# A change to a kernel

A Trainium2 kernel in raw Bass. Each change is traced through the code before it is run; then its result is given, and at the end why.

## The inputs

From the reference program:

~~~python
kernel_name = 'mk_gnn_ffn_d2_gnn_r16_1f936d'
~~~

The reference program's inputs, by name, type and shape:

~~~text
x: float32 [625, 512]
src: int32 [20000]
dst: int32 [20000]
L0_gnn_W_conv: float32 [512, 128]
L0_gnn_b_conv: float32 [128]
L0_gnn_W_lin: float32 [128, 512]
L0_gnn_b_lin: float32 [512]
L0_ffn_Wa: float32 [3, 160, 160]
L0_ffn_ba: float32 [3, 160]
L0_ffn_Ws: float32 [3, 160, 160]
L0_ffn_bs: float32 [3, 160]
L1_gnn_W: float32 [3, 512, 512]
L1_gnn_b: float32 [3, 512]
L1_ffn_Wr: float32 [15, 512]
L1_ffn_br: float32 [15]
L1_ffn_W1: float32 [16, 512, 2048]
L1_ffn_b1: float32 [16, 2048]
L1_ffn_W2: float32 [16, 2048, 512]
L1_ffn_b2: float32 [16, 512]
~~~

## The kernel

This version passes the check below. Parts that the changes do not touch are left out, as marked.

~~~python
from contextlib import ExitStack
import numpy as np
import concourse.bass as bass
from concourse import mybir
F32 = mybir.dt.float32
BF16 = mybir.dt.bfloat16
F16 = mybir.dt.float16
I32 = mybir.dt.int32
U32 = mybir.dt.uint32
ALU = mybir.AluOpType
ACT = mybir.ActivationFunctionType
AX = mybir.AxisListType
N_NODES, DIM, N_EDGES = 625, 512, 20000
NCH = 5
NC = N_NODES // NCH
KD = DIM // 128
HALF = (N_NODES + 1) // 2
NPAD = 2 * HALF
HALVES = ((0, HALF), (HALF, N_NODES))
EPS = 1e-5
RING = 4
GROUP = RING * NC
EG = N_EDGES // GROUP
DW = NC + 1
ACT_D = 2
GE = 160
GM, GT = 128, GE - 128
CASES = 4
NT = CASES + 1
NF = 5
RESULT = 100
NE, HID = 16, 2048
MH = HID // 128
SA, SB_ = 64, 32
SLOTS = SA + SB_
MORE = (N_NODES - 1) // SLOTS
MAX_PAIRS = NE // 2 + -(-MORE // 2)
TAB = 2 * MAX_PAIRS
ROUND = 12582912.0
def build(nc, x, src, dst, Wconv, bconv, Wlin, blin, Wa, ba, Ws, bs, Wg, bg, Wr, br, W1, b1, W2, b2, out):
    ctx = ExitStack()
    with ctx:
        ctx.enter_context(nc.allow_non_contiguous_dma(reason="small bias columns"))
        def sb(name, shape, dt=F32):
            return ctx.enter_context(nc.sbuf_tensor(name, shape, dt))
        def sem(name):
            return ctx.enter_context(nc.semaphore(name))
        w1_sb = [sb(f"w1_{b}", [128, KD, HID]) for b in range(2)]
        w2_sb = [sb(f"w2_{b}", [128, MH, DIM]) for b in range(2)]
        xs = sb("xs", [128, NCH, DIM])
        xn = sb("xn", [128, NCH, DIM])
        XT = sb("XT", [128, 4 * NPAD])
        H = sb("H", [128, NCH * DIM])
        FB = sb("FB", [128, 4 * NPAD])
        C = sb("C", [128, NCH, NPAD])
        G = sb("G", [128, KD * DIM])
# ... lines 57 to 62 left out
        iota = sb("iota", [128, NPAD], F16)
        rev = sb("rev", [128, NCH, 64], F16)
        stats = sb("stats", [128, NCH, 6])
        mv = sb("mv", [128, NCH, 2])
        rstd = sb("rstd", [128, NCH])
# ... lines 68 to 77 left out
        gidx = sb("gidx", [128, NCH], U32)
        ranges = sb("ranges", [1, 3, NCH], I32)
        tab = sb("tab", [1, TAB], I32)
        npairs_t = sb("npairs_t", [1, 1], I32)
# ... lines 82 to 84 left out
        P = ctx.enter_context(nc.psum_tensor("P", [128, 8, 512], F32))
        sqd = H[:, 1504:1504 + (ACT_D * DW + 1) // 2].bitcast(BF16)[:, 0:ACT_D * DW].rearrange("p (r n) -> p r n", r=ACT_D)
        assert RING * HALF + RING * DW // 2 <= 1504
        S = H[:, 0:RING * HALF].bitcast(BF16).rearrange("p (r n) -> p r n", r=RING)
        D = H[:, RING * HALF:RING * HALF + RING * DW // 2].bitcast(BF16).rearrange("p (r n) -> p r n", r=RING)
# ... lines 90 to 111 left out
        def ffn_features(layer, t):
            if t < CASES:
                return (FB if layer else XT)[:, t * N_NODES:(t + 1) * N_NODES]
            return H[:, layer * N_NODES:(layer + 1) * N_NODES]
        def ffn_group(g):
            layer, h, t = g // (2 * NT), g // NT % 2, g % NT
            return (layer, t) + HALVES[h]
        bg2_b = FB[:, 0:DIM]
        wr_nat = XT[0:15, 1280:1280 + DIM]
        h_sb = H[:, 0:3 * DIM].rearrange("p (t n) -> p t n", t=3)
        xT = [H[:, 1536 + b * KD * SLOTS:1536 + (b + 1) * KD * SLOTS].rearrange("p (k s) -> p k s", k=KD) for b in range(2)]
        hT = FB[:, 0:MH * SLOTS].rearrange("p (m s) -> p m s", m=MH)
        xr = [XT[0:SLOTS, b * DIM:(b + 1) * DIM] for b in range(2)]
        y_sb = [XT[:, 1024 + b * 384:1024 + (b + 1) * 384] for b in range(2)]
        b1_nat = G[:, 0:256].rearrange("p (h n) -> p h n", h=2)
        b1T = G[:, 256:512]
        bT = [G[:, 512 + b * MH:512 + (b + 1) * MH] for b in range(2)]
        b2g = C[0:NC, :, 0:DIM]
        x_dram = nc.dram_tensor("x_rows", [(TAB + 1) * SLOTS, DIM], F32, kind="Internal").ap()
        y_dram = nc.dram_tensor("y_rows", [TAB * SLOTS, DIM], F32, kind="Internal").ap()
        def sv(at, *dims):
            n = int(np.prod(dims))
            v = small[:, at:at + n]
            names = " ".join(f"d{i}" for i in range(len(dims)))
            if len(dims) > 1:
                v = v.rearrange(f"p ({names}) -> p {names}", **{f"d{i}": d for i, d in enumerate(dims)})
            return v
# ... lines 139 to 149 left out
        s_dve = sem("dve_chain")
        s_var, s_std, s_ln = sem("var_ready"), sem("std_ready"), sem("layernorm_ready")
# ... lines 152 to 156 left out
        s_blk, s_h0s = sem("block_counted"), sem("h0_scaled")
        s_sq, s_dis, s_disc, s_A = (sem(n) for n in ("sqrt_degree_ready", "dis_ready", "dis_col", "adjacency_ready"))
        s_dcp = sem("dis_col_product")
        s_agg0, s_agg0c, s_lin, s_x1 = sem("agg0_ready"), sem("agg0_copied"), sem("lin_ready"), sem("x1_ready")
        s_feat, s_fT, s_fTc, s_wmid, s_wmidc = (sem(n) for n in ("feat_ready", "featT", "featT_copied", "wmid_T", "wmid_copied"))
        s_fm, s_fd, s_fa, s_y3 = sem("ffn_mm"), sem("ffn_dve_copied"), sem("ffn_act_copied"), sem("ffn_out_ready")
        s_y3c, s_wint = sem("ffn_out_copied"), sem("win_tail_copied")
        s_xsum = sem("x1_plus_norm")
        s_gh, s_ghc, s_ga, s_gac, s_x3 = (sem(n) for n in ("gnn_h", "gnn_h_copied", "gnn_agg", "gnn_agg_copied", "x3_ready"))
        s_wrT, s_wrTc, s_lg, s_oh, s_rank, s_table = (sem(n) for n in ("wr_T", "wr_T_copied", "logits", "onehot16", "ranks", "table_ready"))
        s_scat, s_b2g, s_b1, s_b1T, s_b1Tc, s_x3b = (sem(n) for n in
            ("rows_scattered", "b2_gathered", "b1_in", "b1_transposed", "b1_copied", "x3_plus_b2"))
        s_xT, s_xTc = sem("tile_transposed"), sem("tile_copied")
        s_h, s_hc, s_hT, s_gelu, s_l2 = (sem(n) for n in ("hidden_bank", "hidden_copied", "hidden_transposed", "gelu_done", "expert_out"))
        s_bTc, s_ycp, s_w1u = sem("tile_bias_copied"), sem("y_copied"), sem("w1_rows_used")
        s_yst = [sem(f"y_stored{b}") for b in range(2)]
        s_gat, s_fin, s_out, s_stored = [sem(f"y_gathered{c}") for c in range(NCH)], sem("final_ready"), sem("out_stored"), sem("all_tiles_stored")
        block = ctx.enter_context(nc.Block())
        def rows16(n):
            return ((0, n // 16 * 16), (n // 16 * 16, n))
        n_zero, n_ffnw = [0], [0]
        @block.sync
        def _(sp):
            for i, e in enumerate((src, dst)):
                sp.dma_start(ei[:, i, :], e.rearrange("(g e) -> g e", e=GROUP)).then_inc(s_edges, 16)
            xv = x.rearrange("(c p) d -> p c d", p=NC)
            for a, b in rows16(NC):
                sp.dma_start(xs[a:b, :, :], xv[a:b]).then_inc(s_x, 16)
            sp.dma_start(wconv, Wconv.rearrange("(k p) n -> p k n", p=128)).then_inc(s_wconv, 16)
            sp.wait_ge(s_zero, 1)
            blk = SLOTS * NCH
            for rows, first in ((x_dram, 0), (y_dram, NE * SLOTS)):
                for at in range(first, rows.shape[0], blk):
                    k = min(blk, rows.shape[0] - at) // SLOTS
                    sp.dma_start(rows[at:at + k * SLOTS, :].rearrange("(p c) n -> p c n", p=SLOTS), xn[0:SLOTS, 0:k, :]).then_inc(s_yz, 16)
                    n_zero[0] += 16
            sp.dma_start(bconv_c[:, :], bconv.rearrange("(p a) -> p a", a=1)).then_inc(s_cols, 16)
            for l in range(2):
                sp.dma_start(bg_c[:, l, :], bg[l, :].rearrange("(k p) -> p k", p=128)).then_inc(s_cols, 16)
            sp.dma_start(br_b[0:NC, :], br.rearrange("(a n) -> a n", a=1).to_broadcast([NC, 15])).then_inc(s_cols, 16)
            for q, (w, b) in enumerate(((Wa, ba), (Ws, bs))):
                loads = [(wnat[:, q, :], w[1, 0:GM, 0:GM]),
# ... lines 199 to 229 left out
            sp.wait_ge(s_blk, NCH)
            sp.dma_start(blin_b[0:NC, :], blin.rearrange("(a n) -> a n", a=1).to_broadcast([NC, DIM])).then_inc(s_blin, 16)
            sp.wait_ge(s_h0, 2)
            sp.dma_start(wlin, Wlin).then_inc(s_wlin, 16)
            sp.wait_ge(s_y3, 3)
            for l in range(3):
# ... lines 236 to 238 left out
                if l == 0:
                    sp.dma_start(bg2_b[0:NC, :], bg[2:3, :].to_broadcast([NC, DIM])).then_inc(s_bg2, 16)
            sp.wait_ge(s_gh, NCH * 3)
            sp.dma_start(b1_nat, b1.rearrange("e (m p) -> (e m) p", p=128).rearrange("(h r) p -> r h p", h=2)).then_inc(s_b1, 16)
            def load_rows(b, i):
                sp.dma_start(xr[b], x_dram[bass.ds(i * SLOTS, SLOTS), :]).then_inc(s_xr[b], 16)
            sp.wait_ge(s_scat, 16 * NCH)
            load_rows(0, 0)
            load_rows(1, 1)
            sp.wait_ge(s_xT, 1)
            load_rows(0, 2)
            pairs = sp.value_load(npairs_t[0:1, 0:1], min_val=NE // 2, max_val=MAX_PAIRS)
            with sp.Fori(0, pairs - 1) as p:
                for b in range(2):
                    done = 2 * p + b + 1
                    e = sp.value_load(tab[0:1, bass.ds(done + 1, 1)], min_val=0, max_val=NE - 1)
                    for k in range(KD):
                        if k < KD - 1:
                            sp.wait_ge(s_w1u, (done - 1) * (KD - 1) + k + 1)
                        else:
                            sp.wait_ge(s_h, done * 3)
                        sp.dma_start(w1_sb[b][:, k, :], W1[bass.ds(e, 1), k * 128:(k + 1) * 128, :].rearrange("a p n -> (a p) n")).then_inc(s_w1[b], 16)
                    sp.wait_ge(s_xT, done + 1)
                    load_rows(1 - b, done + 2)
                    for q in range(4):
                        sp.wait_ge(s_l2, 4 * (done - 1) + q + 1)
                        sp.dma_start(w2_sb[b][:, 4 * q:4 * q + 4, :],
                                     W2[bass.ds(e, 1), q * DIM:(q + 1) * DIM, :].rearrange("a (m p) n -> p (a m) n", p=128)).then_inc(s_w2[b][q], 16)
            for c in range(NCH):
                sp.wait_ge(s_fin, c + 1)
                for i, (a, b) in enumerate(rows16(NC)):
                    sp.dma_start(out[c * NC + a:c * NC + b, :], xs[a:b, c, :]).then_inc(s_out, 16)
            sp.wait_ge(s_out, 16 * 2 * NCH)
        @block.gpsimd
        def _(pool):
            n = [0]
            def link(ins):
                n[0] += 1
                ins.then_inc(s_pool, 1)
                pool.wait_ge(s_pool, n[0])
            nc.gpsimd.iota(iota_i[:, :], pattern=[[1, NPAD]], base=0, channel_multiplier=0).then_inc(s_iota, 1)
            nc.gpsimd.iota(rev_i, pattern=[[0, NCH * 4], [-1, 16]], base=16, channel_multiplier=0).then_inc(s_rev, 1)
            nc.gpsimd.memset(wnat[:, 4, :], 0.0)
            nc.gpsimd.memset(w3_T[:, :, :], 0.0)
            nc.gpsimd.memset(xn[:, :, :], 0.0).then_inc(s_zero, 1)
            link(nc.gpsimd.memset(ident[:, :], 0.0))
            nc.gpsimd.affine_select(out=ident[:, :], in_=ident[:, :], compare_op=ALU.not_equal, fill=1.0, base=0,
                                    pattern=[[-1, 128]], channel_multiplier=1).then_inc(s_ident, 1)
            nc.gpsimd.iota(thr_i[:, :], pattern=[[SLOTS, 16]], base=SLOTS, channel_multiplier=0).then_inc(s_iota, 1)
            nc.gpsimd.memset(ones[:, :], 1.0).then_inc(s_ones, 1)
            link(nc.gpsimd.memset(ones16[:, :], 1.0))
            nc.gpsimd.affine_select(out=tri16[:, :], in_=ones16[:, :], compare_op=ALU.is_gt, fill=0.0, base=0,
                                    pattern=[[1, 128]], channel_multiplier=-1).then_inc(s_ones, 1)
            link(nc.gpsimd.memset(loops[:, :], 0.0))
            nc.gpsimd.affine_select(out=ident16, in_=ident16, compare_op=ALU.not_equal, fill=1.0, base=0,
                                    pattern=[[-1, NC]], channel_multiplier=1).then_inc(s_loops, 1)
            nc.gpsimd.memset(G[:, 1024:1024 + 4 * GE], 0.0).then_inc(s_winz, 1)
            pool.wait_ge(s_blin, 16)
            pool.wait_ge(s_ln, 1)
            nc.gpsimd.tensor_tensor(xs[0:NC, :, :], xs[0:NC, :, :],
                                    blin_b[0:NC, :].unsqueeze(1).to_broadcast([NC, NCH, DIM]), ALU.add).then_inc(s_xb, 1)
            pool.wait_ge(s_ln, 2)
            nc.gpsimd.tensor_tensor(xs[0:NC, :, :], xs[0:NC, :, :], xn[0:NC, :, :], ALU.add).then_inc(s_xsum, 1)
            pool.wait_ge(s_table, 1)
            for c in range(NCH):
                nc.gpsimd.indirect_dma_start(out=x_dram[:, :], out_offset=bass.IndirectOffsetOnAxis(ap=gidx[0:NC, c:c + 1], axis=0),
                                             in_=xn[0:NC, c, :], in_offset=None).then_inc(s_scat, 16)
            for c in range(NCH):
                nc.gpsimd.indirect_dma_start(out=b2g[:, c, :], out_offset=None, in_=b2,
                                             in_offset=bass.IndirectOffsetOnAxis(ap=lidx[0:NC, c:c + 1], axis=0)).then_inc(s_b2g, 16)
            pool.wait_ge(s_b2g, 16 * NCH)
            nc.gpsimd.tensor_tensor(xs[0:NC, :, :], xs[0:NC, :, :], b2g, ALU.add).then_inc(s_x3b, 1)
            pairs = pool.value_load(npairs_t[0:1, 0:1], min_val=NE // 2, max_val=MAX_PAIRS)
            for b in range(2):
                pool.wait_ge(s_yst[b], 96 * pairs + 96)
            pool.sem_inc(s_stored, 1)
            pool.wait_ge(s_stored, 1)
            for c in range(NCH):
                nc.gpsimd.indirect_dma_start(out=xn[0:NC, c, :], out_offset=None, in_=y_dram[:, :],
                                             in_offset=bass.IndirectOffsetOnAxis(ap=gidx[0:NC, c:c + 1], axis=0)).then_inc(s_gat[c], 16)
            for c in range(NCH):
                pool.wait_ge(s_gat[c], 16)
        @block.scalar
        def _(act):
            ln_no = [0]
            def sqrt_var():
                ln_no[0] += 1
                act.wait_ge(s_var, ln_no[0])
                nc.scalar.activation(rstd[0:NC, :], rstd[0:NC, :], ACT.Sqrt).then_inc(s_std, 1)
            tp_no = [0]
            def copy_chunk(c, bank):
                tp_no[0] += 1
                act.wait_ge(s_tp, tp_no[0])
                nc.scalar.activation(XTn[:, :, c * NC:(c + 1) * NC], P[:, bank, 0:KD * NC].rearrange("p (k n) -> p k n", k=KD),
                                     ACT.Copy).then_inc(s_tpc, 1)
            def copy_transposed():
                for c in range(NCH):
                    copy_chunk(c, c)
# ... lines 337 to 356 left out
            for t in range(NCH):
                if t < NCH - 1:
                    target_onehots(t + 1)
                act.wait_ge(s_blk, t + 1)
                nc.scalar.activation(dis_r[0:NC, t * NC:(t + 1) * NC], P[0:NC, 2 * (t % 3) + 1, NC:2 * NC], ACT.Sqrt).then_inc(s_sq, 1)
                if t == 0:
                    act.wait_ge(s_wmid, 1)
# ... lines 364 to 388 left out
            for l in range(2):
                for g in range(2 * KD):
                    m, (a, b) = g // 2, HALVES[g % 2]
                    act.wait_ge(s_ga, l * (2 * KD) + g + 1)
                    nc.scalar.activation(XTn[:, m, a:b], P[:, (5 + g) % 8, 0:b - a], ACT.Relu,
                                         bias=bg_c[:, l, m:m + 1]).then_inc(s_gac, 1)
            sqrt_var()
            copy_transposed()
            act.sem_inc(s_ycp, 1)
            for b in range(2):
                act.sem_inc(s_yst[b], 96)
            act.wait_ge(s_table, 1)
            pairs = act.value_load(npairs_t[0:1, 0:1], min_val=NE // 2, max_val=MAX_PAIRS)
            with act.Fori(0, pairs) as p:
                for b in range(2):
                    i = 2 * p + b
                    act.wait_ge(s_bTc, i + 1)
# ... lines 406 to 412 left out
                    act.wait_ge(s_hT, 3 * i + 3)
                    for m in range(MH):
                        g = nc.scalar.activation(hT[:, m, SA:SLOTS], P[:, 0, m * SB_:(m + 1) * SB_], ACT.Gelu, bias=bT[b][:, m:m + 1])
                        if m % 4 == 3:
                            g.then_inc(s_gelu, 1)
                    act.wait_ge(s_l2, 4 * i + 4)
                    act.wait_ge(s_yst[b], 96 * p + 96)
                    nc.scalar.activation(y_sb[b][:, 256:384], P[:, 5, 0:128], ACT.Copy)
                    nc.scalar.activation(y_sb[b][:, 0:256], P[:, 7, 0:256], ACT.Copy).then_inc(s_ycp, 1)
                    act.wait_ge(s_ycp, i + 2)
                    for g in range(2):
                        act.dma_start(y_dram[bass.ds(i * SLOTS, SA), g * 256:(g + 1) * 256], y_sb[b][g * SA:(g + 1) * SA, 0:256]).then_inc(s_yst[b], 16)
                    for g in range(4):
                        act.dma_start(y_dram[bass.ds(i * SLOTS + SA, SB_), g * 128:(g + 1) * 128], y_sb[b][g * SB_:(g + 1) * SB_, 256:384]).then_inc(s_yst[b], 16)
        @block.tensor
        def _(pe):
            pe.wait_ge(s_ident, 1)
            pe.wait_ge(s_er, 1)
            for i in range(2):
                for j in range(RING):
# ... lines 433 to 436 left out
            for i in range(2):
                mm = nc.tensor.matmul(P[0:1, 7, i * EG:(i + 1) * EG], stats[0:EG, 0, i:i + 1], ident[0:EG, 0:EG], start=True, stop=True)
            mm.then_inc(s_mmrow, 1)
            pe.wait_ge(s_ones, 2)
            pe.wait_ge(s_loops, 1)
            pe.wait_ge(s_range, 1)
            def count_block(t):
                b0 = 2 * (t % 3)
                odd = t % 2
                if t >= 3:
                    pe.wait_ge(s_A, t - 2)
                length = pe.value_load(ranges[0:1, 1, t:t + 1], min_val=1, max_val=EG)
                base = pe.value_load(ranges[0:1, 2, t:t + 1], min_val=0, max_val=NCH * EG)
                nc.tensor.matmul(P[0:NC, b0, 0:4 * NC], ident16, loops[0:NC, 0:4 * NC], start=True, stop=False, skip_group_check=True)
                nc.tensor.matmul(P[0:NC, b0 + 1, 0:2 * NC], ident16, loops[0:NC, 0:2 * NC], start=True, stop=False, skip_group_check=True)
                with pe.Fori(0, length) as u:
                    for j in range(RING):
                        pe.wait_ge(s_onehot, (base + u) * RING + j + 1)
                        if j < ACT_D:
                            pe.wait_ge(s_dhot, (base + u) * ACT_D + ACT_D + j + 1)
                        hot = D[0:NC, j, odd:odd + NC]
                        for m in range(NCH):
                            nc.tensor.matmul(P[0:NC, b0 + m // 4, (m % 4) * NC:(m % 4 + 1) * NC], S[0:NC, j, m * NC:(m + 1) * NC], hot,
                                             start=False, stop=False, skip_group_check=True)
                        nc.tensor.matmul(P[0:NC, b0 + 1, NC:2 * NC], ones16[0:NC, 0:NC], hot,
                                         start=False, stop=False, skip_group_check=True).then_inc(s_used, 1)
                nc.tensor.matmul(P[0:NC, b0 + 1, NC:2 * NC], ones16[0:NC, 0:NC], ident16, start=False, stop=False, skip_group_check=True)
                w = GROUP - t * NC
                nc.tensor.matmul(P[0:NC, b0, 0:4 * NC], ident16, loops[0:NC, w:w + 4 * NC], start=False, stop=True, skip_group_check=True)
                nc.tensor.matmul(P[0:NC, b0 + 1, 0:2 * NC], ident16, loops[0:NC, w + 4 * NC:w + 6 * NC],
                                 start=False, stop=True, skip_group_check=True).then_inc(s_blk, 1)
            def transpose_chunk(c, bank):
                for k in range(KD):
                    t = nc.tensor.transpose(P[:, bank, k * NC:(k + 1) * NC], xn[0:NC, c, k * 128:(k + 1) * 128], ident[0:NC, 0:NC])
                t.then_inc(s_tp, 1)
            def conv_chunk(c, bank, at):
                pe.wait_ge(s_tpc, c + 1)
                for k in range(KD):
                    mm = nc.tensor.matmul(P[0:NC, bank, at:at + 128], XTn[:, k, c * NC:(c + 1) * NC],
                                          wconv[:, k, :], start=(k == 0), stop=(k == KD - 1))
                if c >= 3:
                    mm.then_inc(s_h0, 1)
            count_block(0)
            pe.wait_ge(s_ffnw, n_ffnw[0])
# ... lines 481 to 483 left out
                nc.tensor.transpose(P[:, bank, at:at + 128], wnat[:, k, :], ident[:, :])
            for k in range(KD):
                t = nc.tensor.transpose(P[:, 7, k * 15:(k + 1) * 15], wr_nat[:, k * 128:(k + 1) * 128], ident[0:15, 0:15])
            t.then_inc(s_wmid, 1)
            count_block(1)
            pe.wait_ge(s_wmidc, 3)
            pe.wait_ge(s_ln, 1)
            pe.wait_ge(s_wconv, 16)
            transpose_chunk(0, 6)
            for t in range(2, NCH):
                count_block(t)
                conv_chunk(t - 2, 7, (t - 2) * 128)
                transpose_chunk(t - 1, 6)
            pe.wait_ge(s_A, 4)
            transpose_chunk(4, 0)
            conv_chunk(3, 7, 3 * 128)
            conv_chunk(4, 1, 0)
            ln_no = [1]
            def transpose_norm():
                ln_no[0] += 1
                pe.wait_ge(s_ln, ln_no[0])
                for c in range(NCH):
                    transpose_chunk(c, c)
            pe.wait_ge(s_dis, NCH)
            for c in range(NCH):
                mm = nc.tensor.matmul(P[0:NC, 5, 400 + c:401 + c], dis_r[0:1, c * NC:(c + 1) * NC], ones[0:1, 0:1], start=True, stop=True)
            mm.then_inc(s_dcp, 1)
            pe.wait_ge(s_h0s, 1)
            pe.wait_ge(s_A, NCH)
            for c in range(NCH):
                for i, (a, b) in enumerate(HALVES):
                    mm = nc.tensor.matmul(P[:, 2 + i, 0:b - a], h0[0:NC, c, :], C[0:NC, c, a:b], start=(c == 0), stop=(c == NCH - 1))
                    if c == NCH - 1:
                        mm.then_inc(s_agg0, 1)
            pe.wait_ge(s_agg0c, 2)
            pe.wait_ge(s_wlin, 16)
# ... lines 520 to 530 left out
            for g in range(4 * NT):
# ... lines 532 to 546 left out
                else:
                    nc.tensor.matmul(bank, wmid[:, 4, :], ffn_features(0, CASES)[:, a:b], start=True, stop=False, skip_group_check=True)
                    for c in range(CASES):
                        mm = nc.tensor.matmul(P[c * GT:(c + 1) * GT, g % 8, 0:b - a], wmid[:, 3, c * GT:(c + 1) * GT],
                                              ffn_features(0, c)[:, a:b], start=False, stop=True, skip_group_check=True)
                mm.then_inc(s_fm, 1)
            for h, (a, b) in enumerate(HALVES):
                done = 2 * NT + (h + 1) * NT
# ... lines 555 to 567 left out
            def gnn_h(l):
                pe.wait_ge(s_gw, 16 * (l + 1))
                for c in range(NCH):
                    for k in range(KD):
                        mm = nc.tensor.matmul(P[0:NC, c, :], XTn[:, k, c * NC:(c + 1) * NC], Gw[:, k, :], start=(k == 0), stop=(k == KD - 1))
                    mm.then_inc(s_gh, 1)
            pe.wait_ge(s_tpc, 2 * NCH)
            with pe.Fori(0, 2) as l:
                gnn_h(l)
                pe.wait_ge(s_ghc, l * NCH + NCH)
                for g in range(2 * KD):
                    m, (a, b) = g // 2, HALVES[g % 2]
                    for c in range(NCH):
                        mm = nc.tensor.matmul(P[:, (5 + g) % 8, 0:b - a], Hn[0:NC, c, m * 128:(m + 1) * 128], C[0:NC, c, a:b],
                                              start=(c == 0), stop=(c == NCH - 1))
                    mm.then_inc(s_ga, 1)
                pe.wait_ge(s_gac, l * (2 * KD) + 2 * KD)
            gnn_h(2)
            pe.wait_ge(s_ghc, 3 * NCH)
            for t in range(NCH):
                for c in range(NCH):
                    mm = nc.tensor.matmul(P[0:NC, (5 + t) % 8, :], C[0:NC, c, t * NC:(t + 1) * NC], Hn[0:NC, c, :],
                                          start=(c == 0), stop=(c == NCH - 1))
                mm.then_inc(s_ga, 1)
            pe.wait_ge(s_x3, NCH)
            transpose_norm()
            for c in range(NCH):
                pe.wait_ge(s_tpc, 2 * NCH + c + 1)
                for k in range(KD):
                    mm = nc.tensor.matmul(P[0:NC, 7, c * 15:(c + 1) * 15], XTn[:, k, c * NC:(c + 1) * NC], wr_T[:, k, :],
                                          start=(k == 0), stop=(k == KD - 1))
            mm.then_inc(s_lg, 1)
            pe.wait_ge(s_oh, 1)
            for c in range(NCH):
# ... lines 602 to 604 left out
            for c in range(NCH):
                mm = nc.tensor.matmul(P[0:NC, 6, 128:128 + NE], ones16[0:NC, 0:NC], oh16[0:NC, c, :], start=(c == 0), stop=(c == NCH - 1))
            mm.then_inc(s_rank, 1)
            pe.wait_ge(s_b1, 16)
            for h in range(2):
                t = nc.tensor.transpose(P[:, 5, h * 128:(h + 1) * 128], b1_nat[:, h, :], ident[:, :])
            t.then_inc(s_b1T, 1)
            def transpose_rows(use, b):
                pe.wait_ge(s_xr[b], 16 * use)
                for k in range(KD):
                    t = nc.tensor.transpose(P[:, 6, k * SLOTS:(k + 1) * SLOTS], xr[b][:, k * 128:(k + 1) * 128], ident[0:SLOTS, 0:SLOTS])
                t.then_inc(s_xT, 1)
            pe.wait_ge(s_table, 1)
            transpose_rows(1, 0)
            pairs = pe.value_load(npairs_t[0:1, 0:1], min_val=NE // 2, max_val=MAX_PAIRS)
            with pe.Fori(0, pairs) as p:
                for b in range(2):
                    i = 2 * p + b
                    pe.wait_ge(s_xTc, i + 1)
                    pe.wait_ge(s_w1[b], 16 * KD * (p + 1))
                    w1a = w1_sb[b][:, :, :].rearrange("p k (h j g n) -> p k h g j n", h=2, j=4, g=2)
                    for rd in range(2):
                        for k in range(KD):
                            for g in range(2):
                                mm = nc.tensor.matmul(P[g * SA:(g + 1) * SA, rd, :], xT[b][:, k, 0:SA], w1a[:, k, rd, g],
                                                      start=(k == 0), stop=(k == KD - 1))
                        mm.then_inc(s_h, 1)
                    w1b = w1_sb[b][:, :, :].rearrange("p k (j r n) -> p k r j n", j=4, r=4)
                    for k in range(KD):
# ... lines 634 to 637 left out
                                t = nc.tensor.transpose(P[:, 3 + rd, j * 128:(j + 1) * 128], h_sb[:, rd, j * 128:(j + 1) * 128], ident[:, :])
                            t.then_inc(s_hT, 1)
                        for g in range(4):
                            mm = nc.tensor.matmul(P[g * SB_:(g + 1) * SB_, 2, :], xT[b][:, k, SA:SLOTS], w1b[:, k, g],
                                                  start=(k == 0), stop=(k == KD - 1))
                        mm.then_inc(s_h if k == KD - 1 else s_w1u, 1)
                    transpose_rows(p + 1 + b, 1 - b)
                    def second_a(q):
                        pe.wait_ge(s_w2[b][q], 16 * (p + 1))
                        pe.wait_ge(s_gelu, 8 * i + q + 1)
                        for m in range(4 * q, 4 * q + 4):
                            for g in range(2):
                                nc.tensor.matmul(P[g * SA:(g + 1) * SA, 7, 0:256], hT[:, m, 0:SA], w2_sb[b][:, m, g * 256:(g + 1) * 256],
                                                 start=(m == 0), stop=(m == MH - 1))
                    def second_b(q):
                        pe.wait_ge(s_gelu, 8 * i + 4 + q + 1)
                        for m in range(4 * q, 4 * q + 4):
                            for g in range(4):
                                mm = nc.tensor.matmul(P[g * SB_:(g + 1) * SB_, 5, 0:128], hT[:, m, SA:SLOTS], w2_sb[b][:, m, g * 128:(g + 1) * 128],
                                                      start=(m == 0), stop=(m == MH - 1))
                        mm.then_inc(s_l2, 1)
                    pe.wait_ge(s_ycp, i + 1)
                    second_a(0)
# ... lines 661 to 671 left out
        def _(dve):
            n = [0]
            def link(ins):
                n[0] += 1
                ins.then_inc(s_dve, 1)
                dve.wait_ge(s_dve, n[0])
# ... lines 678 to 681 left out
            nc.vector.tensor_reduce(stats[0:EG, 0, 0:1], er[:, 1, :], AX.X, ALU.min)
            nc.vector.tensor_reduce(stats[0:EG, 0, 1:2], er[:, 1, :], AX.X, ALU.max).then_inc(s_mm, 1)
            dve.wait_ge(s_iota, 2)
            nc.vector.tensor_copy(thr[:, :], thr_i[:, :])
# ... lines 686 to 712 left out
            nc.vector.tensor_copy(ranges[0:1, 1, :], cnt)
            tt(ranges[0:1, 2, :], cum5, cnt, ALU.subtract).then_inc(s_range, 1)
            dve.wait_ge(s_range, 1)
            dve.sem_inc(s_used, RING)
            dve.sem_inc(s_dhot, ACT_D)
            def onehots(t):
                lo_g = dve.value_load(ranges[0:1, 0, t:t + 1], min_val=0, max_val=EG - 1)
                length = dve.value_load(ranges[0:1, 1, t:t + 1], min_val=1, max_val=EG)
                base = dve.value_load(ranges[0:1, 2, t:t + 1], min_val=0, max_val=NCH * EG)
                even = t * NC - t % 2
                with dve.Fori(0, length) as u:
                    for j in range(RING):
                        dve.wait_ge(s_used, (base + u) * RING + j + 1)
                        hot = ts(S[0:NC, j, :], iota[0:NC, :], ef[0:NC, 0, j, bass.ds(lo_g + u, 1)], None, ALU.is_equal)
                        if j >= ACT_D:
                            hot = ts(D[0:NC, j, :], iota[0:NC, even:even + DW], ef[0:NC, 1, j, bass.ds(lo_g + u, 1)], None, ALU.is_equal)
                        hot.then_inc(s_onehot, 1)
            def scale_block(t):
                cols = slice(t * NC, (t + 1) * NC)
                row = dis_r[0:NC, cols]
                dve.wait_ge(s_sq, t + 1)
                nc.vector.reciprocal(row, row).then_inc(s_dis, 1)
                dve.wait_ge(s_dis, t + 1)
                b0 = 2 * (t % 3)
                tt(C[0:NC, 0:4, cols], P[0:NC, b0, 0:4 * NC].rearrange("p (m n) -> p m n", m=4),
                   row.unsqueeze(1).to_broadcast([NC, 4, NC]), ALU.mult)
                tt(C[0:NC, 4, cols], P[0:NC, b0 + 1, 0:NC], row, ALU.mult).then_inc(s_A, 1)
            ln_no = [0]
            def norm(chunk_ready=None):
                for c in range(NCH):
                    if chunk_ready:
                        chunk_ready(c)
                    last = nc.vector.bn_stats(stats[0:NC, c, :], xs[0:NC, c, :])
                link(last)
                for c in range(NCH):
                    last = nc.vector.bn_aggr(mv[0:NC, c, :], stats[0:NC, c, :])
                link(last)
                ts(rstd[0:NC, :], mv[0:NC, :, 1], EPS, None, ALU.add).then_inc(s_var, 1)
                ln_no[0] += 1
                dve.wait_ge(s_std, ln_no[0])
                link(nc.vector.reciprocal(rstd[0:NC, :], rstd[0:NC, :]))
                for c in range(NCH):
                    last = ts(xn[0:NC, c, :], xs[0:NC, c, :], mv[0:NC, c, 0:1], rstd[0:NC, c:c + 1], ALU.subtract, ALU.mult)
                last.then_inc(s_ln, 1)
            onehots(0)
            dve.wait_ge(s_x, 32)
            dve.wait_ge(s_yz, n_zero[0])
            norm()
            for t in range(1, NCH):
                onehots(t)
# ... lines 763 to 767 left out
            dve.wait_ge(s_h0c, 2)
            tt(h0[0:NC], h0[0:NC], dis_c[0:NC, :].unsqueeze(2).to_broadcast([NC, NCH, 128]), ALU.mult).then_inc(s_h0s, 1)
            dve.wait_ge(s_xb, 1)
            def x1_chunk(c):
                dve.wait_ge(s_lin, c + 1)
                tt(xs[0:NC, c, :], xs[0:NC, c, :], P[0:NC, c, :], ALU.add).then_inc(s_x1, 1)
                dve.wait_ge(s_x1, c + 1)
            norm(x1_chunk)
            dve.wait_ge(s_ln, 2)
            dve.wait_ge(s_win, 16 * 20)
            nc.vector.tensor_copy(win_tail[0:2 * NF], win[0:2 * NF, :, GM:GE]).then_inc(s_wint, 1)
            gt, mx, t1 = sv(0, NCH, 64), sv(320, 4 * NCH), sv(340, 4 * NCH)
            m3, madd, msub, act2, nadd = sv(380, NCH, 3), sv(400, NCH), sv(405, NCH), sv(410, NCH), sv(415, NCH)
            stt(gt[0:NC], xn[0:NC, :, 16:80], 0.5, rev[0:NC, :, :], ALU.is_gt, ALU.mult)
            ts(m3[0:NC], xn[0:NC, :, 0:3], 0.5, None, ALU.is_gt)
# ... lines 783 to 786 left out
            stt(feat[0:NC, :, 0:2, :].rearrange("p c f s -> p c (f s)"), mx[0:NC, :].rearrange("p (c g) -> p c g", g=4), 0.0,
                t1[0:NC, :].rearrange("p (c g) -> p c g", g=4), ALU.is_gt, ALU.mult).then_inc(s_feat, 1)
            link(tt(madd[0:NC, :], m3[0:NC, :, 0], m3[0:NC, :, 1], ALU.mult))
            link(tt(nadd[0:NC, :], m3[0:NC, :, 0], madd[0:NC, :], ALU.subtract))
# ... lines 791 to 803 left out
            dve.wait_ge(s_y3, 1)
            ts(y3T[:, 0:HALF], P[0:2 * CASES, 4, 0:HALF], b3_c[:, 0:1], None, ALU.add).then_inc(s_y3c, 1)
            dve.wait_ge(s_y3, 3)
            y3 = P[0:NC, 6, 0:2 * CASES * NCH].rearrange("p (c n) -> p c n", c=NCH)
# ... lines 808 to 823 left out
            with dve.Fori(0, 3) as l:
                for c in range(NCH):
                    dve.wait_ge(s_gh, l * NCH + c + 1)
                    ts(Hn[0:NC, c, :], P[0:NC, c, :], dis_c[0:NC, c:c + 1], None, ALU.mult).then_inc(s_ghc, 1)
            dve.wait_ge(s_bg2, 16)
            def x3_chunk(c):
                dve.wait_ge(s_ga, 4 * KD + c + 1)
                link(tt(xn[0:NC, c, :], P[0:NC, (5 + c) % 8, :], bg2_b[0:NC, :], ALU.add))
                stt(xs[0:NC, c, :], xn[0:NC, c, :], 0.0, xs[0:NC, c, :], ALU.max, ALU.add).then_inc(s_x3, 1)
                dve.wait_ge(s_x3, c + 1)
            norm(x3_chunk)
            bits = sv(0, NCH, 15)
            level = [None, sv(80, NCH, 2), sv(90, NCH, 4), sv(110, NCH, 8), leaf]
            dve.wait_ge(s_lg, 1)
            dve.wait_ge(s_cols, 16 * 4)
            link(tt(bits[0:NC], P[0:NC, 7, 0:NCH * 15].rearrange("p (c n) -> p c n", n=15),
                    br_b[0:NC, :].unsqueeze(1).to_broadcast([NC, NCH, 15]), ALU.add))
# ... lines 841 to 862 left out
            def picked(to, values):
                link(tt(pick[0:NC], leaf[0:NC], values, ALU.mult))
                link(nc.vector.tensor_reduce(to[0:NC, :], pick[0:NC], AX.X, ALU.add))
            picked(rk, P[0:NC, 6, 0:NCH * NE].rearrange("p (c e) -> p c e", e=NE))
            picked(ce, cumx[0:NC, :].unsqueeze(1).to_broadcast([NC, NCH, NE]))
            picked(le, iota[0:NC, 0:NE].unsqueeze(1).to_broadcast([NC, NCH, NE]))
            link(tt(ce[0:NC, :], ce[0:NC, :], le[0:NC, :], ALU.subtract))
            link(stt(ge[0:NC, :], rk[0:NC, :], float(SLOTS), ce[0:NC, :], ALU.is_ge, ALU.mult))
            link(tt(ge[0:NC, :], ge[0:NC, :], le[0:NC, :], ALU.add))
            nc.vector.tensor_copy(lidx[0:NC, :], le[0:NC, :])
            stt(gidx[0:NC, :], ge[0:NC, :], float(SLOTS), rk[0:NC, :], ALU.mult, ALU.add)
            nc.vector.tensor_copy(eid[0:1, 0:NE], iota[0:1, 0:NE])
            link(tt(cmpq[0:1], cum[0:1, :].unsqueeze(1).to_broadcast([1, TAB - NE, NE]),
                    iota[0:1, 0:TAB - NE].unsqueeze(2).to_broadcast([1, TAB - NE, NE]), ALU.is_le))
            link(nc.vector.tensor_reduce(eid[0:1, NE:TAB], cmpq[0:1], AX.X, ALU.add))
            ts(tab[0:1, :], eid[0:1, :], float(NE - 1), None, ALU.min)
            link(ts(more[0:1, 0:4], iota[0:1, 0:4], 2.0, cum[0:1, NE - 1:NE], ALU.mult, ALU.is_lt))
            link(nc.vector.tensor_reduce(more[0:1, 4:5], more[0:1, 0:4], AX.X, ALU.add))
            ts(npairs_t[0:1, :], more[0:1, 4:5], float(NE // 2), None, ALU.add).then_inc(s_table, 1)
            dve.wait_ge(s_b1T, 1)
            nc.vector.tensor_copy(b1T, P[:, 5, 0:256]).then_inc(s_b1Tc, 1)
            def copy_inputs(i, b):
                dve.wait_ge(s_xT, i + 1)
                nc.vector.tensor_copy(xT[b], P[:, 6, 0:KD * SLOTS].rearrange("p (k s) -> p k s", k=KD)).then_inc(s_xTc, 1)
            dve.wait_ge(s_table, 1)
            copy_inputs(0, 0)
            dve.wait_ge(s_b1Tc, 1)
            pairs = dve.value_load(npairs_t[0:1, 0:1], min_val=NE // 2, max_val=MAX_PAIRS)
            with dve.Fori(0, pairs) as p:
                for b in range(2):
                    i = 2 * p + b
                    e = dve.value_load(tab[0:1, bass.ds(i, 1)], min_val=0, max_val=NE - 1)
                    for t in range(2):
                        dve.wait_ge(s_h, 3 * i + t + 1)
                        nc.vector.tensor_copy(h_sb[:, t, :], P[:, t, :]).then_inc(s_hc, 1)
                    nc.vector.tensor_copy(bT[b], b1T[:, bass.ds(e * MH, MH)]).then_inc(s_bTc, 1)
                    dve.wait_ge(s_h, 3 * i + 3)
                    nc.vector.tensor_copy(h_sb[:, 2, :], P[:, 2, :]).then_inc(s_hc, 1)
                    copy_inputs(i + 1, 1 - b)
            dve.wait_ge(s_x3b, 1)
            for c in range(NCH):
                dve.wait_ge(s_gat[c], 16)
                tt(xs[0:NC, c, :], xs[0:NC, c, :], xn[0:NC, c, :], ALU.add).then_inc(s_fin, 1)
_INS = ["x", "src", "dst", "L0_gnn_W_conv", "L0_gnn_b_conv", "L0_gnn_W_lin", "L0_gnn_b_lin", "L0_ffn_Wa", "L0_ffn_ba",
        "L0_ffn_Ws", "L0_ffn_bs", "L1_gnn_W", "L1_gnn_b", "L1_ffn_Wr", "L1_ffn_br", "L1_ffn_W1", "L1_ffn_b1",
        "L1_ffn_W2", "L1_ffn_b2"]
def kernel(**inputs):
# ... lines 910 to 915 left out
    for name in _INS:
        a = _np.ascontiguousarray(inputs[name])
        arrays[f"in_{name}"] = a
        args.append(nc.dram_tensor(f"in_{name}", a.shape, _mybir.dt.from_np(a.dtype), kind="ExternalInput").ap())
    args.append(nc.dram_tensor("out_0", (N_NODES, DIM), _mybir.dt.float32, kind="ExternalOutput").ap())
# ... lines 921 to 924 left out
~~~

## The check

Each version is built for the chip and then run in the instruction-level simulator with its race detector on. The run must end, and the outputs must be finite and agree with the reference within bounds. A version can fail by a data race, a semaphore race, a deadlock, NaN or inf, wrong values, a read of memory that it has not written, or a refusal by the build. The simulator fills memory that was never written with NaN and refuses most reads of bytes that still belong to an earlier tile.

## Change 1, to the kernel above

~~~diff
--- before.py
+++ after.py
@@ -123,6 +123,7 @@
         hT = FB[:, 0:MH * SLOTS].rearrange("p (m s) -> p m s", m=MH)
         xr = [XT[0:SLOTS, b * DIM:(b + 1) * DIM] for b in range(2)]
         y_sb = [XT[:, 1024 + b * 384:1024 + (b + 1) * 384] for b in range(2)]
+        sel = XT[:, 1792:1792 + NCH * SLOTS].rearrange("p (c s) -> p c s", c=NCH)
         b1_nat = G[:, 0:256].rearrange("p (h n) -> p h n", h=2)
         b1T = G[:, 256:512]
         bT = [G[:, 512 + b * MH:512 + (b + 1) * MH] for b in range(2)]
@@ -160,6 +161,7 @@
         s_agg0, s_agg0c, s_lin, s_x1 = sem("agg0_ready"), sem("agg0_copied"), sem("lin_ready"), sem("x1_ready")
         s_feat, s_fT, s_fTc, s_wmid, s_wmidc = (sem(n) for n in ("feat_ready", "featT", "featT_copied", "wmid_T", "wmid_copied"))
         s_fm, s_fd, s_fa, s_y3 = sem("ffn_mm"), sem("ffn_dve_copied"), sem("ffn_act_copied"), sem("ffn_out_ready")
+        s_keys, s_sel = sem("row_keys_ready"), sem("tile0_selector_ready")
         s_y3c, s_wint = sem("ffn_out_copied"), sem("win_tail_copied")
         s_xsum = sem("x1_plus_norm")
         s_gh, s_ghc, s_ga, s_gac, s_x3 = (sem(n) for n in ("gnn_h", "gnn_h_copied", "gnn_agg", "gnn_agg_copied", "x3_ready"))
@@ -172,6 +174,8 @@
         s_yst = [sem(f"y_stored{b}") for b in range(2)]
         s_gat, s_fin, s_out, s_stored = [sem(f"y_gathered{c}") for c in range(NCH)], sem("final_ready"), sem("out_stored"), sem("all_tiles_stored")
         block = ctx.enter_context(nc.Block())
+        ALL_CHUNKS = ((0, NCH),)
+        LAST_CHUNKS = ((0, 3), (3, 4), (4, 5))
         def rows16(n):
             return ((0, n // 16 * 16), (n // 16 * 16, n))
         n_zero, n_ffnw = [0], [0]
@@ -243,10 +247,9 @@
             def load_rows(b, i):
                 sp.dma_start(xr[b], x_dram[bass.ds(i * SLOTS, SLOTS), :]).then_inc(s_xr[b], 16)
             sp.wait_ge(s_scat, 16 * NCH)
-            load_rows(0, 0)
             load_rows(1, 1)
-            sp.wait_ge(s_xT, 1)
             load_rows(0, 2)
+            sp.wait_ge(s_table, 1)
             pairs = sp.value_load(npairs_t[0:1, 0:1], min_val=NE // 2, max_val=MAX_PAIRS)
             with sp.Fori(0, pairs - 1) as p:
                 for b in range(2):
@@ -294,12 +297,12 @@
                                     pattern=[[-1, NC]], channel_multiplier=1).then_inc(s_loops, 1)
             nc.gpsimd.memset(G[:, 1024:1024 + 4 * GE], 0.0).then_inc(s_winz, 1)
             pool.wait_ge(s_blin, 16)
-            pool.wait_ge(s_ln, 1)
+            pool.wait_ge(s_ln, NCH)
             nc.gpsimd.tensor_tensor(xs[0:NC, :, :], xs[0:NC, :, :],
                                     blin_b[0:NC, :].unsqueeze(1).to_broadcast([NC, NCH, DIM]), ALU.add).then_inc(s_xb, 1)
-            pool.wait_ge(s_ln, 2)
+            pool.wait_ge(s_ln, 2 * NCH)
             nc.gpsimd.tensor_tensor(xs[0:NC, :, :], xs[0:NC, :, :], xn[0:NC, :, :], ALU.add).then_inc(s_xsum, 1)
-            pool.wait_ge(s_table, 1)
+            pool.wait_ge(s_keys, 1)
             for c in range(NCH):
                 nc.gpsimd.indirect_dma_start(out=x_dram[:, :], out_offset=bass.IndirectOffsetOnAxis(ap=gidx[0:NC, c:c + 1], axis=0),
                                              in_=xn[0:NC, c, :], in_offset=None).then_inc(s_scat, 16)
@@ -308,9 +311,10 @@
                                              in_offset=bass.IndirectOffsetOnAxis(ap=lidx[0:NC, c:c + 1], axis=0)).then_inc(s_b2g, 16)
             pool.wait_ge(s_b2g, 16 * NCH)
             nc.gpsimd.tensor_tensor(xs[0:NC, :, :], xs[0:NC, :, :], b2g, ALU.add).then_inc(s_x3b, 1)
+            pool.wait_ge(s_table, 1)
             pairs = pool.value_load(npairs_t[0:1, 0:1], min_val=NE // 2, max_val=MAX_PAIRS)
             for b in range(2):
-                pool.wait_ge(s_yst[b], 96 * pairs + 96)
+                pool.wait_ge(s_yst[b], 32 * pairs + 32)
             pool.sem_inc(s_stored, 1)
             pool.wait_ge(s_stored, 1)
             for c in range(NCH):
@@ -320,11 +324,12 @@
                 pool.wait_ge(s_gat[c], 16)
         @block.scalar
         def _(act):
-            ln_no = [0]
-            def sqrt_var():
-                ln_no[0] += 1
-                act.wait_ge(s_var, ln_no[0])
-                nc.scalar.activation(rstd[0:NC, :], rstd[0:NC, :], ACT.Sqrt).then_inc(s_std, 1)
+            batch_no = [0]
+            def sqrt_var(batches=ALL_CHUNKS):
+                for first, end in batches:
+                    batch_no[0] += 1
+                    act.wait_ge(s_var, batch_no[0])
+                    nc.scalar.activation(rstd[0:NC, first:end], rstd[0:NC, first:end], ACT.Sqrt).then_inc(s_std, 1)
             tp_no = [0]
             def copy_chunk(c, bank):
                 tp_no[0] += 1
@@ -392,11 +397,11 @@
                     act.wait_ge(s_ga, l * (2 * KD) + g + 1)
                     nc.scalar.activation(XTn[:, m, a:b], P[:, (5 + g) % 8, 0:b - a], ACT.Relu,
                                          bias=bg_c[:, l, m:m + 1]).then_inc(s_gac, 1)
-            sqrt_var()
+            sqrt_var(LAST_CHUNKS)
             copy_transposed()
             act.sem_inc(s_ycp, 1)
             for b in range(2):
-                act.sem_inc(s_yst[b], 96)
+                act.sem_inc(s_yst[b], 32)
             act.wait_ge(s_table, 1)
             pairs = act.value_load(npairs_t[0:1, 0:1], min_val=NE // 2, max_val=MAX_PAIRS)
             with act.Fori(0, pairs) as p:
@@ -416,14 +421,14 @@
                         if m % 4 == 3:
                             g.then_inc(s_gelu, 1)
                     act.wait_ge(s_l2, 4 * i + 4)
-                    act.wait_ge(s_yst[b], 96 * p + 96)
+                    act.wait_ge(s_yst[b], 32 * p + 32)
                     nc.scalar.activation(y_sb[b][:, 256:384], P[:, 5, 0:128], ACT.Copy)
                     nc.scalar.activation(y_sb[b][:, 0:256], P[:, 7, 0:256], ACT.Copy).then_inc(s_ycp, 1)
                     act.wait_ge(s_ycp, i + 2)
-                    for g in range(2):
-                        act.dma_start(y_dram[bass.ds(i * SLOTS, SA), g * 256:(g + 1) * 256], y_sb[b][g * SA:(g + 1) * SA, 0:256]).then_inc(s_yst[b], 16)
-                    for g in range(4):
-                        act.dma_start(y_dram[bass.ds(i * SLOTS + SA, SB_), g * 128:(g + 1) * 128], y_sb[b][g * SB_:(g + 1) * SB_, 256:384]).then_inc(s_yst[b], 16)
+                    act.dma_start(y_dram[bass.ds(i * SLOTS, SA), :].rearrange("s (g n) -> g s n", g=2),
+                                  y_sb[b][:, 0:256]).then_inc(s_yst[b], 16)
+                    act.dma_start(y_dram[bass.ds(i * SLOTS + SA, SB_), :].rearrange("s (g n) -> g s n", g=4),
+                                  y_sb[b][:, 256:384]).then_inc(s_yst[b], 16)
         @block.tensor
         def _(pe):
             pe.wait_ge(s_ident, 1)
@@ -487,7 +492,7 @@
             t.then_inc(s_wmid, 1)
             count_block(1)
             pe.wait_ge(s_wmidc, 3)
-            pe.wait_ge(s_ln, 1)
+            pe.wait_ge(s_ln, NCH)
             pe.wait_ge(s_wconv, 16)
             transpose_chunk(0, 6)
             for t in range(2, NCH):
@@ -501,8 +506,8 @@
             ln_no = [1]
             def transpose_norm():
                 ln_no[0] += 1
-                pe.wait_ge(s_ln, ln_no[0])
                 for c in range(NCH):
+                    pe.wait_ge(s_ln, (ln_no[0] - 1) * NCH + c + 1)
                     transpose_chunk(c, c)
             pe.wait_ge(s_dis, NCH)
             for c in range(NCH):
@@ -614,8 +619,13 @@
                 for k in range(KD):
                     t = nc.tensor.transpose(P[:, 6, k * SLOTS:(k + 1) * SLOTS], xr[b][:, k * 128:(k + 1) * 128], ident[0:SLOTS, 0:SLOTS])
                 t.then_inc(s_xT, 1)
+            pe.wait_ge(s_sel, 1)
+            for k in range(KD):
+                for c in range(NCH):
+                    mm = nc.tensor.matmul(P[:, 6, k * SLOTS:(k + 1) * SLOTS], xn[0:NC, c, k * 128:(k + 1) * 128], sel[0:NC, c, :],
+                                          start=(c == 0), stop=(c == NCH - 1))
+            mm.then_inc(s_xT, 1)
             pe.wait_ge(s_table, 1)
-            transpose_rows(1, 0)
             pairs = pe.value_load(npairs_t[0:1, 0:1], min_val=NE // 2, max_val=MAX_PAIRS)
             with pe.Fori(0, pairs) as p:
                 for b in range(2):
@@ -641,7 +651,7 @@
                             mm = nc.tensor.matmul(P[g * SB_:(g + 1) * SB_, 2, :], xT[b][:, k, SA:SLOTS], w1b[:, k, g],
                                                   start=(k == 0), stop=(k == KD - 1))
                         mm.then_inc(s_h if k == KD - 1 else s_w1u, 1)
-                    transpose_rows(p + 1 + b, 1 - b)
+                    transpose_rows(p + 1, 1 - b)
                     def second_a(q):
                         pe.wait_ge(s_w2[b][q], 16 * (p + 1))
                         pe.wait_ge(s_gelu, 8 * i + q + 1)
@@ -737,23 +747,23 @@
                 tt(C[0:NC, 0:4, cols], P[0:NC, b0, 0:4 * NC].rearrange("p (m n) -> p m n", m=4),
                    row.unsqueeze(1).to_broadcast([NC, 4, NC]), ALU.mult)
                 tt(C[0:NC, 4, cols], P[0:NC, b0 + 1, 0:NC], row, ALU.mult).then_inc(s_A, 1)
-            ln_no = [0]
-            def norm(chunk_ready=None):
-                for c in range(NCH):
-                    if chunk_ready:
-                        chunk_ready(c)
-                    last = nc.vector.bn_stats(stats[0:NC, c, :], xs[0:NC, c, :])
-                link(last)
-                for c in range(NCH):
-                    last = nc.vector.bn_aggr(mv[0:NC, c, :], stats[0:NC, c, :])
-                link(last)
-                ts(rstd[0:NC, :], mv[0:NC, :, 1], EPS, None, ALU.add).then_inc(s_var, 1)
-                ln_no[0] += 1
-                dve.wait_ge(s_std, ln_no[0])
-                link(nc.vector.reciprocal(rstd[0:NC, :], rstd[0:NC, :]))
-                for c in range(NCH):
-                    last = ts(xn[0:NC, c, :], xs[0:NC, c, :], mv[0:NC, c, 0:1], rstd[0:NC, c:c + 1], ALU.subtract, ALU.mult)
-                last.then_inc(s_ln, 1)
+            batch_no = [0]
+            def norm(chunk_ready=None, batches=ALL_CHUNKS):
+                for first, end in batches:
+                    for c in range(first, end):
+                        if chunk_ready:
+                            chunk_ready(c)
+                        last = nc.vector.bn_stats(stats[0:NC, c, :], xs[0:NC, c, :])
+                    link(last)
+                    for c in range(first, end):
+                        last = nc.vector.bn_aggr(mv[0:NC, c, :], stats[0:NC, c, :])
+                    link(last)
+                    ts(rstd[0:NC, first:end], mv[0:NC, first:end, 1], EPS, None, ALU.add).then_inc(s_var, 1)
+                    batch_no[0] += 1
+                    dve.wait_ge(s_std, batch_no[0])
+                    link(nc.vector.reciprocal(rstd[0:NC, first:end], rstd[0:NC, first:end]))
+                    for c in range(first, end):
+                        ts(xn[0:NC, c, :], xs[0:NC, c, :], mv[0:NC, c, 0:1], rstd[0:NC, c:c + 1], ALU.subtract, ALU.mult).then_inc(s_ln, 1)
             onehots(0)
             dve.wait_ge(s_x, 32)
             dve.wait_ge(s_yz, n_zero[0])
@@ -773,7 +783,7 @@
                 tt(xs[0:NC, c, :], xs[0:NC, c, :], P[0:NC, c, :], ALU.add).then_inc(s_x1, 1)
                 dve.wait_ge(s_x1, c + 1)
             norm(x1_chunk)
-            dve.wait_ge(s_ln, 2)
+            dve.wait_ge(s_ln, 2 * NCH)
             dve.wait_ge(s_win, 16 * 20)
             nc.vector.tensor_copy(win_tail[0:2 * NF], win[0:2 * NF, :, GM:GE]).then_inc(s_wint, 1)
             gt, mx, t1 = sv(0, NCH, 64), sv(320, 4 * NCH), sv(340, 4 * NCH)
@@ -831,7 +841,7 @@
                 link(tt(xn[0:NC, c, :], P[0:NC, (5 + c) % 8, :], bg2_b[0:NC, :], ALU.add))
                 stt(xs[0:NC, c, :], xn[0:NC, c, :], 0.0, xs[0:NC, c, :], ALU.max, ALU.add).then_inc(s_x3, 1)
                 dve.wait_ge(s_x3, c + 1)
-            norm(x3_chunk)
+            norm(x3_chunk, LAST_CHUNKS)
             bits = sv(0, NCH, 15)
             level = [None, sv(80, NCH, 2), sv(90, NCH, 4), sv(110, NCH, 8), leaf]
             dve.wait_ge(s_lg, 1)
@@ -870,7 +880,10 @@
             link(stt(ge[0:NC, :], rk[0:NC, :], float(SLOTS), ce[0:NC, :], ALU.is_ge, ALU.mult))
             link(tt(ge[0:NC, :], ge[0:NC, :], le[0:NC, :], ALU.add))
             nc.vector.tensor_copy(lidx[0:NC, :], le[0:NC, :])
-            stt(gidx[0:NC, :], ge[0:NC, :], float(SLOTS), rk[0:NC, :], ALU.mult, ALU.add)
+            link(stt(key[0:NC, :], ge[0:NC, :], float(SLOTS), rk[0:NC, :], ALU.mult, ALU.add))
+            nc.vector.tensor_copy(gidx[0:NC, :], key[0:NC, :]).then_inc(s_keys, 1)
+            tt(sel[0:NC], iota[0:NC, 0:SLOTS].unsqueeze(1).to_broadcast([NC, NCH, SLOTS]),
+               key[0:NC, :].unsqueeze(2).to_broadcast([NC, NCH, SLOTS]), ALU.is_equal).then_inc(s_sel, 1)
             nc.vector.tensor_copy(eid[0:1, 0:NE], iota[0:1, 0:NE])
             link(tt(cmpq[0:1], cum[0:1, :].unsqueeze(1).to_broadcast([1, TAB - NE, NE]),
                     iota[0:1, 0:TAB - NE].unsqueeze(2).to_broadcast([1, TAB - NE, NE]), ALU.is_le))
~~~

### Trace

1. The diff, in order.
- New view `sel`, XT columns 1792 to 2272.
- New semaphores `s_keys`, `s_sel`; new tuples `ALL_CHUNKS`, `LAST_CHUNKS`.
- SP drops the load of tile 0 and its `s_xT` wait, and adds an `s_table` wait.
- Pool: `s_ln` thresholds 5 and 10; scatter on `s_keys`; a later `s_table` wait; `s_yst` threshold 32 per pair.
- ACT: batched `sqrt_var`; two y stores per tile in place of six.
- PE: `s_ln` waits per chunk; tile 0 built in bank 6 by matmuls on `sel`; `transpose_rows(p + 1, 1 - b)`.
- DVE: batched `norm`, one `s_ln` increment per chunk; `key`, `gidx`, `sel` computed apart.

2. `sel` bytes. XT has 4 * 626 = 2504 columns, and 1792 + 5 * 96 = 2272, so it fits. `y_sb` covers 1024 to 1792, `xr` 0 to 1024, and `wr_nat` ends at 1792. Does `sel` overwrite XTn data that PE still reads? The logits matmuls are the last printed XTn readers. DVE passes `dve.wait_ge(s_lg, 1)` long before it writes `sel`, and ACT's copies precede those matmuls through `s_tpc`. No overlap in time.

3. Names. `key` is used but the diff does not define it. `ge`, `rk`, `le` and `ce` also come from left-out lines, so the definition and bytes of `key` are not visible. Where it is used, `link(stt(key...))` completes before `gidx` and `sel` read it. The `sel` operands are iota as fp16 (0 to 95, exact) and a key held as a number compared for equality. Both SBUF inputs start at partition 0 and the output is fp32 in SBUF, which is legal for VectorE.

4. `s_keys`. The `lidx` copy is issued before the linked `key` instruction, and VectorE's queue is strict FIFO. `gidx` carries the increment itself. Pool then scatters from xn and gathers into C. C's last PE readers are the final aggregation matmuls, and DVE waited for those in `x3_chunk` with `4 * KD + c + 1`. Is `xs += b2g` now too early? Every `norm` read of xs precedes `s_lg`, and the final DVE add waits `s_x3b`. It is ordered.

5. Tile 0 on PE. `lhsT` is xn[0:125, c, 128 columns] and `rhs` is sel[0:125, c, 0:96], giving a [128, 96] output. Four blocks fill 384 of bank 6's 512 words. Each k group runs c = 0..4 from start to stop before the next starts. The next start clears the bank's written bits but not the finished data. The result at (d, s) is the xn row whose key is s, and 0 for an empty slot. That equals the transpose of the zero-filled, scattered tile.

6. Bank 6 before that. It held ranks at columns 0 to 80 and counts at 128 to 144. DVE's rank read is linked in `picked(rk, ...)`. `cumx`, derived from the counts, is used in a later linked `picked`. Both precede `s_sel`. The derivation of `cum` is left out. PE then waits `s_table` before `value_load`, and `copy_inputs(0, 0)` waits `s_xT >= 1`, which the last of the 20 matmuls supplies.

7. Row loads. SP issues `load_rows(1, 1)` and `load_rows(0, 2)` after `s_scat` = 80, so each `s_xr` goes to 16. PE at p=0, b=0 waits `s_xr[1] >= 16` and reads tile 1. At p=0, b=1 it waits `s_xr[0] >= 16` and reads tile 2, which is right because tile 0 no longer uses that buffer. SP at p=0, b=0 has done=1, waits `s_xT >= 2` and loads tile 3 into xr[1]. At b=1 it waits 3 and loads tile 4 into xr[0]. A middle trip, p=4, b=0: done=9, wait 10, load tile 11 into xr[1]; PE's p=5, b=0 wants 96 = 1 + 5 loads of 16. Last: SP runs pairs - 1 trips, so each buffer gets `pairs` loads, and PE's last wait is 16 * pairs. The highest tile is 2 * pairs = 22 at most, inside the 23 tiles of `x_dram`.

8. Control reads. SP's `value_load(npairs_t)` follows the new `s_table` wait, and so does Pool's. `tab` is written before `npairs_t` on DVE with links between. Could the SP wait deadlock? DVE reaches `s_table` from `s_lg` and `s_rank` without needing SP's row loads. PE's `s_b1` comes from an SP load issued before `s_scat`. No cycle.

9. `norm` counts. Norm 1 brings `s_ln` to 5, matching Pool and PE. Norm 2 reaches 10. `transpose_norm` with ln_no=3 waits 11..15, and with ln_no=4 waits 16..20. `s_var` and `s_std` run 1, 2, 3, then 4, 5, 6. ACT's `sqrt_var(LAST_CHUNKS)` matches these if the left-out ACT lines call it three times.

10. Norm 4 overlap. Batch (0,3) normalises chunks 0..2, then chunk 3 runs, then 4. Can PE overwrite a bank DVE still reads? `x3_chunk(3)` reads bank 0 and `x3_chunk(4)` bank 1, while transposes write banks 0 to 4. PE still has `pe.wait_ge(s_x3, NCH)` first, and each `s_x3` follows the linked PSUM read. All five reads are complete. The xn, rstd, mv and stats slices are disjoint across batches. Each batch links bn_stats, bn_aggr and reciprocal before the dependent reads. ACT finishes three square roots before copying transposes; PE's transposes and DVE's batches do not wait for those copies.

11. xn lifetime. PE reads xn for tile 0 while Pool's scatter also reads it. The only later writer is the final gather, after `s_stored`. That follows `s_yst`, whose stores follow `s_l2` from PE, later than the `sel` matmuls.

12. y stores. `y_sb[b][:, 0:256]` has partition g*64+s. The destination `"s (g n) -> g s n"` walks g, s, n, the same order over 128*256 elements. The second is g*32+s with 128 columns, also in order. The partition side steps in dim 0 only. The shapes are [2, 64, 256] against [128, 256]; whether the builder takes equal counts in unequal shapes is not shown, and the Trainium skill does not say. The slowest dims 2 and 4 limit the DMA engines used, which is a speed matter.

13. `s_yst`. It starts at 32 and each use adds 32. ACT waits 32p + 32, which is all earlier stores into that buffer in full. Pool waits 32 * pairs + 32, the full total, so no partial completion can satisfy it.

14. Weighing. No unordered pair, short count or wrong index appears. What remains is the unseen definition of `key` and the unequal store shapes, the latter a build matter. The riskiest new access is PE's direct use of xn and `sel` into bank 6, closed by `pe.wait_ge(s_sel, 1)` behind the linked rank reads. The version is expected to pass.

Verdict before the run: it passes the check (chance of passing: 83 in 100).

### Result

The version passed the check.

## Why change 1 passed

A near version failed with a data race:

~~~text
RaceCondition: Single-core race (core 0)
READ(npairs_t) without proper synchronization with prior op WRITE(npairs_t) which is DVE instruction #481, but this READ is only synchronized with DVE instructions through #473.
Prior Instruction I-3167 : DVE TensorScalarPtr wait:S[dve_chain]>=81 out=[dt.int32@npairs_t_set:[[1, 1], [1, 1]]] in=[dt.float32@small_set+724:[[728, 1], [1, 1]], 8] op0=AluOpType.add reverse0=False op1=AluOpType.bypass reverse1=False apply_transpose=False is_tensor_scalar_addr=False is_scalar_tensor_tensor=False is_tensor_tensor_scan=False negate_second_output=False  update:S[table_ready]++1
[cut]
~~~

From that version to this one:

~~~diff
--- before.py
+++ after.py
@@ -250,4 +250,5 @@
             load_rows(1, 1)
             load_rows(0, 2)
+            sp.wait_ge(s_table, 1)
             pairs = sp.value_load(npairs_t[0:1, 0:1], min_val=NE // 2, max_val=MAX_PAIRS)
             with sp.Fori(0, pairs - 1) as p:
~~~

The easiest place to break was SP's read of `npairs_t`, the trip count of its loop. DVE writes it in `ts(npairs_t_...).then_inc(s_table, 1)`.

In the passing kernel, Pool ran `pool.wait_ge(s_table, 1)` before the scatter. SP's `sp.wait_ge(s_scat, 16 * NCH)` therefore implied that the table was complete, and so did `sp.wait_ge(s_xT, 1)`, because PE waited on `s_table` before `transpose_rows(1, 0)`. The change removes both guarantees: the scatter now starts on `s_keys`, raised by the `gidx` copy ahead of the table work, and SP's `s_xT` wait is gone. The new `sp.wait_ge(s_table, 1)` before `value_load` restores the order.

The near version differs only by lacking that line. Its message names DVE instruction #481, I-3167, which updates `table_ready`, as the write to `npairs_t`. The read is synchronized only through #473, likely the `gidx` copy that raises `s_keys`. The message does not name the reading engine; SP is the likely one, since the missing wait is SP's.

The deciding rule, from the message and the code: after a compute write, a reader on another engine must wait, directly or through a chain of waits, on the increment of the write itself or of a later compute instruction or drain of the writing engine. `s_scat` now vouches only for the keys.

On a chip. No chip run of this version is shown, and a pass in the simulator leaves that open.

The trace in hindsight. The forecast was right. Step 8 decided it: SP's `value_load(npairs_t)` "follows the new `s_table` wait, and so does Pool's". It did not say that the moved scatter had made that wait necessary, and step 14 named the `sel` matmuls as riskiest instead.

Recounted: at most 11 pairs, so highest tile 22 of 23 in `x_dram`; 96 on `s_xr[1]` is 6 loads; `s_ln` reaches 5, 10, 15 and 20; `s_yst` ends at 32 * pairs + 32.

The pass settles the doubts on the unequal store shapes in step 12 and on `key` in step 3 for this build and simulator. Steps 2, 3, 6 and 9 leaned partly on left-out lines.

To carry over. When a producer's signal is split so that an early semaphore releases part of the consumers, list every engine that reached the later data only through that chain, and check that each now waits on the later semaphore before its read.
